# A change to a kernel

A Trainium2 kernel in raw Bass for eight cores. Each change is traced through the code before it is run; then its result is given, and at the end why.

## The inputs

From the reference program:

~~~python
kernel_name = 'mk_sandwich_d2_jaxref_1024_d2db8f'
~~~

The reference program's inputs, by name, type and shape, before any split over the cores:

~~~text
L0_attn_X: float32 [16, 2048, 1024]
L0_attn_Wq: float32 [1024, 1024]
L0_attn_bq: float32 [1024]
L0_attn_Wk: float32 [1024, 1024]
L0_attn_bk: float32 [1024]
L0_attn_Wv: float32 [1024, 1024]
L0_attn_bv: float32 [1024]
L0_ffn_W_r: float32 [1024, 1024]
L0_ffn_W_k: float32 [1024, 1024]
L0_ffn_W_v: float32 [1024, 1024]
L0_ffn_mu_r: float32 [1024]
L0_ffn_mu_k: float32 [1024]
L1_attn_Wq: float32 [1024, 1024]
L1_attn_Wk: float32 [1024, 1024]
L1_attn_Wv: float32 [1024, 1024]
L1_attn_Wpost: float32 [1024, 1024]
L1_ffn_w_gate: int32 [3072, 1024]
L1_ffn_w_up: int32 [3072, 1024]
L1_ffn_w_down: int32 [1024, 3072]
~~~

## The kernel

This version passes the check below. Parts that the changes do not touch are left out, as marked.

~~~python
import numpy as np
import concourse.bass as bass
import concourse.mybir as mybir
from concourse.bass_utils import run_bass_kernel_spmd
F32 = mybir.dt.float32
BF16 = mybir.dt.bfloat16
I32 = mybir.dt.int32
AF = mybir.ActivationFunctionType
ALU = mybir.AluOpType
AX = mybir.AxisListType
NSEQ = 2
S = 2048
D = 1024
DC = 8
NT = 16
NG = 4
TG = 512
HC = 24
# ... lines 19 to 24 stand in the diff
U = 0.22
class Waits:
    def __init__(self, eng):
        self.eng, self.top = eng, {}
    def wait_ge(self, sem, n):
        if n > self.top.get(sem.name, 0):
            self.eng.wait_ge(sem, n)
            self.top[sem.name] = n
class Tally:
    def __init__(self, nc, name):
        self.sem, self.n = nc.alloc_semaphore(name), 0
    def on(self, ins):
        ins.then_inc(self.sem, 1)
        self.n += 1
class Sems:
    def __init__(self, nc):
        one = nc.alloc_semaphore
        some = lambda name, n: [one(f"{name}{i}") for i in range(n)]
        self.mu, self.l0_bias = one("mu"), one("l0_bias")
        self.l0_w = {"wv": one("l0_wv"), "wqT": one("l0_wqT"), "wkT": one("l0_wkT")}
# ... lines 45 to 51 stand in the diff
        self.x2_in, self.x3_out = some("x2_in", 3), some("x3_out", 3)
        self.w_in, self.turned3 = some("w_in", NW), some("turned3", 2)
        self.z_in, self.out = some("z_in", 2), some("out", 2)
        self.const = one("const")
        self.a_agg, self.a_fac = one("a_agg"), one("a_fac")
        self.o_agg, self.o_fac = one("o_agg"), one("o_fac")
        self.b_agg, self.b_fac = one("b_agg"), one("b_fac")
        self.f_agg, self.f_fac = one("f_agg"), one("f_fac")
        self.c_agg, self.c_fac, self.c_kept = one("c_agg"), one("c_fac"), one("c_kept")
# ... lines 61 to 63 left out
        self.normed, self.turned = one("normed"), one("turned")
        self.flip_act, self.flip_dve = one("flip_act"), one("flip_dve")
        self.v0, self.v0_bias = one("v0"), one("v0_bias")
        self.m, self.m_act, self.m_dve = one("m"), one("m_act"), one("m_dve")
        self.bqk, self.mb, self.uw = one("bqk"), one("mb"), one("uw")
        self.g, self.g_ev, self.w0, self.cq = one("g"), one("g_ev"), one("w0"), one("cq")
        self.s, self.c4, self.e, self.em, self.rs = one("s"), one("c4"), one("e"), one("em"), one("rs")
        self.o_norm, self.x1 = one("o_norm"), one("x1")
        self.carry, self.mixk, self.mixr = one("carry"), one("mixk"), one("mixr")
# ... lines 73 to 85 stand in the diff
        self.up, self.hh, self.dn, self.dn_ev = one("up"), one("hh"), one("dn"), one("dn_ev")
        self.d_norm, self.z = one("d_norm"), one("z")
        self.t_parts, self.t_var, self.t_pow, self.t_by = (
            Tally(nc, "parts"), Tally(nc, "var"), Tally(nc, "pow"), Tally(nc, "by"))
        self.t_dve, self.t_pool = Tally(nc, "dve_step"), Tally(nc, "pool_step")
class Mem:
    def __init__(self, nc):
        self.nc = nc
        self.off = (nc.sbuf_base + 63) // 64 * 64
        sb = self.sb
# ... lines 96 to 100 left out
        self.ones = sb("ones", 64, BF16)
# ... lines 102 to 106 left out
        e0 = w0 + 96 * KB
        self.off = e0
# ... lines 109 to 114 left out
        self.off = w0
        self.wv0 = sb("a_wv", DC * D, BF16)
        self.mm = sb("a_m", DC * D, BF16)
# ... lines 118 to 120 left out
        self.off = o1
# ... lines 122 to 125 left out
        self.off = e1
# ... lines 127 to 138 left out
        assert self.off <= e2
        self.off = e2
        self.vp = [sb(f"a_vp{i}", D, F32) for i in range(8)]
        self.off = w0
        self.w = {nm: sb("b_" + nm, DC * D, BF16) for nm in ("wv", "fr", "wq", "wk", "fk", "fv")}
        self.off = e1
# ... lines 145 to 151 stand in the diff
        self.hx = sb("b_hx", DC * 520, BF16)
        self.hx3 = self.hx[:].rearrange("p (c s) -> p c s", s=520)
# ... lines 154 to 160 stand in the diff
        self.b_n = norm("b_pre")
# ... lines 162 to 182 stand in the diff
        self.cz = [sb(f"c_z{i}", D, F32) for i in range(2)]
        self.ot = [sb(f"c_o{i}", D, F32) for i in range(3)]
        self.ht = [sb(f"c_h{i}", D, BF16) for i in range(2)]
        self.cth = [sb(f"c_th{i}", TG, F32) for i in range(2)]
        self.p_n3, self.x3_n, self.d_n = norm("c_pop"), norm("c_pre"), norm("c_pof")
    def sb(self, name, cols, dt):
        size = cols * (4 if dt in (F32, I32) else 2)
        t = self.nc.alloc_sbuf_tensor_at(name, [128, cols], dt, offset=self.off)
        self.off += (size + 31) // 32 * 32
        assert self.off <= 229368, (name, self.off)
        return t
    def psum(self, ps, p_t, p_n):
# ... lines 195 to 200 stand in the diff
    return lambda a, n=1: t[:, j * 18 + a: j * 18 + a + n]
def stats(v, nc, sems, c, src):
    nc.vector.bn_stats(c(0, 6), src[:, 0:512])
    sems.t_parts.on(nc.vector.bn_stats(c(6, 6), src[:, 512:1024]))
    v.wait_ge(sems.t_parts.sem, sems.t_parts.n)
    return nc.vector.bn_aggr(c(12, 2), c(0, 12))
def factors(g, nc, M, sems, c, var, eps, by=None):
    sems.t_var.on(nc.gpsimd.tensor_scalar(c(14), var, eps, 1.0, op0=ALU.add, op1=ALU.mult))
    g.wait_ge(sems.t_var.sem, sems.t_var.n)
    sems.t_pow.on(nc.gpsimd.tensor_tensor(c(15), c(14), M.mhalf[:, 0:1], op=ALU.pow))
    g.wait_ge(sems.t_pow.sem, sems.t_pow.n)
    scale = c(15)
    if by is not None:
        sems.t_by.on(nc.gpsimd.tensor_tensor(c(14), c(15), by, op=ALU.mult))
        g.wait_ge(sems.t_by.sem, sems.t_by.n)
# ... lines 216 to 229 left out
def t2_free(w, P, sems, who):
    if who is None:
        return
    if who[0] == "kh":
# ... lines 234 to 242 stand in the diff
        G, is_q, p = who[1:]
        k, n = P.out_n["qk", G, is_q, p]
        w.wait_ge(sems.t2_out[k], n)
        if is_q or G == 7:
            w.wait_ge(sems.sq_dve, n_sq_dve(G, is_q, p))
        else:
            w.wait_ge(sems.sq_act, 4 * G + p + 1)
def pair_free(w, sems, who, i):
    if who is None:
        w.wait_ge(sems.e, 32)
        if i == 2:
            w.wait_ge(sems.v0_bias, 32)
# ... lines 255 to 260 left out
    elif who[0] == "v1":
        w.wait_ge(sems.v1_ev, who[1] + 1)
    else:
        G, is_q, p = who[1:]
# ... lines 265 to 299 left out
class Order:
    def __init__(self):
        self.steps, self.at = [], set()
        self.now, self.due, self.n, self.inside = 0.0, [], 0, False
    def put(self, *step):
        self.at.add(step)
        self.steps.append(step)
    def after(self, us, go):
        self.n += 1
        self.due.append((self.now + us, self.n, go))
        self.due.sort(key=lambda d: d[:2])
    def tick(self, us):
        self.now += us
        if not self.inside:
            self.inside = True
            while self.due and self.due[0][0] <= self.now:
                self.due.pop(0)[2]()
            self.inside = False
    def until(self, *step):
        while step not in self.at:
            self.due.pop(0)[2]()
    def drain(self):
        while self.due:
            self.due.pop(0)[2]()
class Plan(Order):
    def __init__(self):
        super().__init__()
        self.xa_in, self.xt_in = set(), set()
        self.turn_n = {}
        self.t2, self.t2_had, self.n_t2 = {}, [None] * 6, 0
        self.out_n, self.outs = {}, [0] * 6
        self.pair, self.pair_had, self.n_pair, self.solo = {}, [None] * 3, 0, False
        self.ab, self.ab_had, self.n_ab = {}, [None] * 2, 0
        self.ot, self.ot_had, self.n_ot = {}, [None] * 3, 0
        self.last_qk = None
        self.layer0()
        self.middle()
        self.last()
    def load_xa(self, n):
        if n >= 64 or n in self.xa_in:
            return
        if n >= 3:
            self.until("turn", *(("a", n - 3) if n - 3 < 32 else ("b", n - 35)))
# ... lines 343 to 346 left out
    def load_xt(self, n):
        if n >= 64 or n in self.xt_in:
            return
        if n >= 4:
            self.until(*(("x1_out", n - 4) if n - 4 < 32 else ("x2_out", n - 36)))
        if n >= 32:
            self.until("x1_out", n - 32)
        self.xt_in.add(n)
        self.put("xt", n)
    def take_t2(self, *who):
        n = self.n_t2
        self.n_t2 += 1
        k = n % 4 if n < 8 else (n - 8) % 6
        self.t2[who] = k, self.t2_had[k]
        self.t2_had[k] = who
        return k
    def store_t2(self, k, *who):
        self.outs[k] += 16
        self.out_n[who] = k, self.outs[k]
    def take_pair(self, *who):
        i = 2 if self.solo else self.n_pair % 3
        self.n_pair += 1
        self.pair[who] = i, self.pair_had[i]
# ... lines 370 to 374 left out
        self.ab[who] = bank, self.ab_had[bank]
# ... lines 376 to 384 left out
    def turn(self, kind, T, lag, used, before=None):
# ... lines 386 to 405 left out
        T = 4 * G + ti
# ... lines 407 to 427 left out
        for T in range(3):
            self.load_xa(T)
        self.put("l0_load")
        for T in range(8):
# ... lines 432 to 435 left out
        for T in range(5, 8):
# ... lines 437 to 449 left out
        for T in range(2):
            self.load_xt(T)
        for T in range(32):
# ... lines 453 to 465 left out
    def tile(self, T):
        G, ti = divmod(T, 4)
# ... lines 468 to 535 left out
    def f_tile(self, T):
        G = T // 4
# ... lines 538 to 560 left out
        def out():
            self.put("x2_out", T)
            self.after(12.0, lambda: self.load_xt(32 + T + 4))
        self.after(4.6, norm)
        self.tick(8 * U)
    def v_tile(self, T):
        self.until("flip", "c", T)
# ... lines 568 to 574 stand in the diff
        who = G, is_q, p
        for ti in range(4):
            self.until("flip", "c", 4 * G + ti)
        if self.solo and self.last_qk:
            self.until("qk_n", *self.last_qk)
        self.last_qk = who
        self.take_pair("qk", *who)
        self.put("qk", *who, 0)
        self.tick(8 * U)
# ... lines 584 to 593 left out
    def middle(self):
        self.put("middle")
        for G in range(8):
# ... lines 597 to 626 left out
            for p in range(4):
                self.qk(G, True, p)
                if p == 3 and G < 6:
                    self.until("flip", "b", 4 * G + 11)
                    self.mix("k", G + 2, 2.2)
            for p in range(4):
                self.qk(G, False, p)
            if G % 4 == 3:
                self.after(4.0, lambda s=G // 4: self.bound(s))
    def go(self, n):
        for _ in range(n):
# ... lines 638 to 652 stand in the diff
            cur = [n, n + 1] if n < 64 * NT else []
            for m in cur:
                self.until("total", m // NT // 8 // NG)
# ... lines 656 to 673 stand in the diff
        self.put("x2_in", T)
    def again(self, T):
        self.take_ot("again", T)
        self.until("x2_in", T)
        self.put("again", T)
    def w_post(self, T, nxt):
        def norm():
            self.put("p_norm", T)
            self.after(1.5, add)
# ... lines 683 to 693 left out
        for half in range(2):
# ... lines 695 to 718 left out
    def down(self, T):
# ... lines 720 to 729 left out
        for half in range(2):
            self.take_ab("down", T, half)
            for k in range(3):
                self.put("down", T, half, k)
                if k == 2 and half:
                    self.after(1.2, stat)
                self.tick(8 * U)
                yield 8 * U
    def ffn(self, G):
        if G >= 2:
            yield from self.down(4 * (G - 2))
# ... lines 741 to 747 stand in the diff
            yield from self.down(4 * (G - 2) + 1)
        if G <= 8:
            yield from self.w_post(4 * (G - 1), True)
            yield from self.w_post(4 * (G - 1) + 1, True)
# ... lines 752 to 777 left out
        for G in range(1, 10):
# ... lines 779 to 792 left out
def pe_program(nc, M, sems, P):
    pe = Waits(nc.tensor)
    mm, S_ = nc.tensor.matmul, sems
# ... lines 796 to 800 left out
    def rows(out, act, at, width, w, half, n=DC):
        for dc in range(n):
            ins = mm(out, act[:, dc * width + at: dc * width + at + 128],
                     w[:, dc * D + half * 512: dc * D + (half + 1) * 512], start=(dc == 0), stop=(dc == n - 1))
        return ins
    n_w = 0
    n_done = {"wp": 0}
    for step, *k in P.steps:
# ... lines 809 to 821 left out
        elif step == "v0":
# ... lines 823 to 829 left out
            elif T > 8 or T >= 3:
                pe.wait_ge(S_.v0_bias, T if T > 8 else T - 2)
# ... lines 832 to 838 left out
        elif step == "m":
            n, = k
            dc, half = divmod(n, 2)
# ... lines 842 to 844 left out
            if n < 4:
                pe.wait_ge(S_.v0_bias, 7 + b // 2)
# ... lines 847 to 856 left out
        elif step == "mb":
# ... lines 858 to 868 left out
            mm(M.p_n[:, 16:17], M.onesf[:], M.bbs[:, 1:2], start=True, stop=True).then_inc(S_.mb, 1)
        elif step == "g":
# ... lines 871 to 875 left out
            pe.wait_ge(S_.v0_bias, 8)
# ... lines 877 to 883 left out
            chunk(M.gb[b], M.mm, oc, M.h0[s][:, gi * TG:], S).then_inc(S_.g, 1)
# ... lines 885 to 896 left out
        elif step == "s":
            T, = k
            G, ti = divmod(T, 4)
# ... lines 900 to 914 left out
        elif step == "kh":
# ... lines 916 to 921 left out
            chunk(M.p_n[:], M.w["fk"], oc, M.xk, TG).then_inc(S_.fk, 1)
# ... lines 923 to 954 left out
        elif step == "v1":
# ... lines 956 to 962 left out
            if h:
                ins.then_inc(S_.v1, 1)
        elif step == "qk":
# ... lines 966 to 973 left out
            if h:
                ins.then_inc(S_.qk, 1)
# ... lines 976 to 996 left out
        elif step == "total":
# ... lines 998 to 1001 left out
            mm(out[:, 0:8], M.onesf[:], M.nx[:, 16:24], start=True, stop=True).then_inc(S_.total, 1)
        elif step == "score":
            n, = k
            J, tc = divmod(n, NT)
            pe.wait_ge(S_.kvq[J % NK], 48 * (J // NK + 1))
            if n >= 2:
                pe.wait_ge(S_.exp, n - 1)
# ... lines 1009 to 1012 left out
            mm(bank[:, 0:512], k_[0:64, tc * 128:(tc + 1) * 128], q_[0:64, :],
               start=True, stop=True, tile_position=(0, 0))
            mm(bank[:, 512:1024], k_[64:128, tc * 128:(tc + 1) * 128], q_[64:128, :],
               start=True, stop=True, tile_position=(64, 0)).then_inc(S_.score, 1)
        elif step == "weigh":
            n, = k
            J, tc = divmod(n, NT)
            if n == 0:
                pe.wait_ge(S_.nrm_max, 28)
                turned(pe, S_, P, "c", 31)
# ... lines 1023 to 1047 stand in the diff
            for q in range(4):
                T = 4 * (n // HC) + q
                pe.wait_ge(S_.turned3[T % 2], 16 * (T // 2 + 1))
            ab_free(pe, S_, P.ab["gate", n][1])
            for dc in range(DC):
                ins = mm(M.ab[0], M.wg[n % NW][:, dc * 128:(dc + 1) * 128], M.h3[:, dc * TG:(dc + 1) * TG],
# ... lines 1054 to 1062 left out
        elif step == "down":
            T, half, part = k
# ... lines 1065 to 1069 left out
            for hc in range(8 * part, 8 * part + 8):
                wd, at = (M.wd[0], hc) if hc < 16 else (M.wd[1], hc - 16)
# ... lines 1072 to 1076 left out
def act_program(nc, M, sems, P):
    act = Waits(nc.scalar)
    do, S_ = nc.scalar.activation, sems
    for step, *k in P.steps:
        if step == "turn":
# ... lines 1082 to 1087 left out
            if kind == "a":
                src = M.xa[T % 3]
                act.wait_ge(S_.xa_in[T % 3], 16 * (T // 3 + 1))
            elif kind == "b":
                src = M.xa[(32 + T) % 3]
                act.wait_ge(S_.xa_in[(32 + T) % 3], 16 * ((32 + T) // 3 + 1))
            else:
                src = M.xt[(32 + T) % 4]
                act.wait_ge(S_.x2, T + 1)
            c = place(t, T)
            do(M.h[n % 2][:], src[:], AF.Identity, scale=c(15), bias=c(17)).then_inc(S_.normed, 1)
        elif step == "flip":
            kind, T = k
            n = P.turn_n[kind, T]
            if n < 8:
                act.wait_ge(S_.turned, n + 1)
                do(M.h0[0][:].rearrange("p (c s) -> p c s", s=S)[:, :, T * 128:(T + 1) * 128],
                   M.p_t[:].rearrange("p (c d) -> p c d", d=128), AF.Identity).then_inc(S_.flip_act, 1)
        elif step == "m":
            n, = k
            dc, half = divmod(n, 2)
            if n % 2:
                act.wait_ge(S_.m, n + 1)
                do(M.mm[:, dc * D + half * 512: dc * D + (half + 1) * 512], M.ps[:, n % 4 * 512:(n % 4 + 1) * 512],
                   AF.Identity).then_inc(S_.m_act, 1)
# ... lines 1113 to 1121 left out
        elif step == "e":
            T, = k
            ncols, c = (T % NT + 1) * 128, att_rows(M, T)
            G, ti = divmod(T, 4)
# ... lines 1126 to 1128 left out
            do(c(4), c(2), AF.Exp, bias=M.cq[:, (G % 2) * 4 + ti: (G % 2) * 4 + ti + 1]).then_inc(S_.em, 1)
        elif step == "o_norm":
# ... lines 1131 to 1134 left out
            do(o[:], o[:], AF.Identity, scale=c(14), bias=c(17)).then_inc(S_.o_norm, 1)
        elif step == "kh":
            oc, = k
            at, who = P.t2["kh", oc]
            act.wait_ge(S_.fk, oc + 1)
            t2_free(act, P, S_, who)
            do(M.t2[at][:, 0:TG], M.p_n[:], AF.Relu).then_inc(S_.relu, 1)
# ... lines 1142 to 1144 left out
        elif step == "k":
            G, p, h = k
            if h:
                at, who = P.t2["k", G, p]
                act.wait_ge(S_.fk, n_keys(G, p))
                t2_free(act, P, S_, who)
                do(M.t2[at][:], M.pair[P.pair["k", G, p][0]], AF.Relu).then_inc(S_.relu, 1)
        elif step == "r":
            T, h = k
            if h:
# ... lines 1155 to 1157 left out
                do(M.th[:], M.pair[P.pair["r", T][0]], AF.Tanh, scale=0.5).then_inc(S_.tanh, 1)
        elif step == "f_norm":
            T, = k
            o, c = M.o[(24 + T) % 3], place(M.f_n, T)
            act.wait_ge(S_.f_fac, T + 1)
            do(o[:], o[:], AF.Identity, scale=c(15), bias=c(17)).then_inc(S_.f_norm, 1)
# ... lines 1164 to 1173 stand in the diff
                at, who = P.t2["q1", G, is_q, p]
                act.wait_ge(S_.qk, n_qk(G, is_q, p))
                t2_free(act, P, S_, who)
                do(M.t2[at][:], M.pair[P.pair["qk", G, is_q, p][0]], AF.Identity).then_inc(S_.q_act, 1)
        elif step == "qk_sq":
            G, is_q, p = k
            if not is_q and G < 7:
                at, who = P.t2["q2", G, is_q, p]
                act.wait_ge(S_.k_dve, n_k_dve(G, is_q, p))
                t2_free(act, P, S_, who)
                do(M.t2[at][:], M.t2[P.t2["q1", G, is_q, p][0]][:], AF.Square).then_inc(S_.sq_act, 1)
        elif step == "prefetch":
            act.wait_ge(S_.fv, 32)
            act.wait_ge(S_.r, 32)
        elif step == "score":
            n, = k
            J, tc = divmod(n, NT)
# ... lines 1191 to 1206 stand in the diff
            act.wait_ge(S_.x2_in[T % 3], 16 * (T // 3 + 1))
            act.wait_ge(S_.c_kept, T + 1)
            ot_free(act, S_, who)
            do(M.ot[at][:], M.cx[T % 3][:], AF.Identity, scale=M.ab2[:, 2 * T: 2 * T + 1],
               bias=M.ab2[:, 2 * T + 1: 2 * T + 2]).then_inc(S_.again, 1)
        elif step == "p_norm":
# ... lines 1213 to 1215 left out
            do(o[:], o[:], AF.Identity, scale=c(15), bias=c(17)).then_inc(S_.p_norm, 1)
        elif step == "h3":
# ... lines 1218 to 1223 left out
            do(M.ht[T % 2][:], M.cx[T % 3][:], AF.Identity, scale=c(15), bias=c(17)).then_inc(S_.h3, 1)
        elif step == "gate":
# ... lines 1226 to 1229 left out
            do(M.cth[n % 2][:], M.ab[0], AF.Tanh, scale=1.0 / 254).then_inc(S_.tanh3, 1)
        elif step == "down":
            T, half, part = k
            if part == 2:
                at, who = P.ot["down", T]
                act.wait_ge(S_.dn, 2 * T + half + 1)
                ot_free(act, S_, who)
                do(M.ot[at][:, half * 512:(half + 1) * 512], M.ab[P.ab["down", T, half][0]],
                   AF.Identity).then_inc(S_.dn_ev, 1)
        elif step == "d_norm":
# ... lines 1240 to 1242 left out
            do(o[:], o[:], AF.Identity, scale=c(15), bias=c(17)).then_inc(S_.d_norm, 1)
def dve_program(nc, M, sems, P):
    v = Waits(nc.vector)
    e, S_, step_done = nc.vector, sems, sems.t_dve
    for step, *k in P.steps:
# ... lines 1248 to 1253 left out
        elif step == "o_stat":
            T, = k
            v.wait_ge(S_.v0_bias, T + 1)
# ... lines 1257 to 1290 left out
        elif step == "flip":
# ... lines 1292 to 1296 left out
            G, ti = divmod(T, 4)
            if kind == "a":
                dst = M.h0[s][:].rearrange("p (c s) -> p c s", s=S)[:, :, i * 128:(i + 1) * 128]
                if s:
                    v.wait_ge(S_.mb, 1)
            elif kind == "b":
                dst = M.hx3[:, :, 8 + ti * 128: 8 + (ti + 1) * 128]
# ... lines 1304 to 1312 left out
            else:
                dst = M.h2[:].rearrange("p (c s) -> p c s", s=TG)[:, :, ti * 128:(ti + 1) * 128]
                if G:
                    v.wait_ge(S_.qk, 8 * G)
            v.wait_ge(S_.turned, n + 1)
            e.tensor_copy(dst, M.p_t[:].rearrange("p (c d) -> p c d", d=128)).then_inc(S_.flip_dve, 1)
        elif step == "v0_bias":
# ... lines 1320 to 1325 left out
            e.tensor_tensor(o[:], M.pair[T % 3 if T < 8 else 2], M.bvb[:], op=ALU.add).then_inc(S_.v0_bias, 1)
        elif step == "bqk":
# ... lines 1328 to 1330 left out
            v.wait_ge(step_done.sem, step_done.n)
            e.tensor_reduce(M.bbs[:, 1:2], M.bpr[:], axis=AX.X, op=ALU.add).then_inc(S_.bqk, 1)
        elif step == "m":
            n, = k
            dc, half = divmod(n, 2)
# ... lines 1336 to 1339 left out
        elif step == "mb":
# ... lines 1341 to 1343 left out
            e.tensor_copy(M.bbs[:, 0:1], M.p_n[:, 16:17]).then_inc(S_.uw, 1)
        elif step == "w":
# ... lines 1346 to 1352 left out
            e.tensor_scalar(M.cq[:, 8 + (G % 2) * 4: 8 + (G % 2) * 4 + 4], M.p_n[:, 0:4], M.bbs[:, 0:1], 1.0 / 32,
                            op0=ALU.add, op1=ALU.mult).then_inc(S_.cq, 1)
        elif step == "s_max":
            T, = k
            G, ti = divmod(T, 4)
# ... lines 1358 to 1365 left out
            v.wait_ge(step_done.sem, step_done.n)
            step_done.on(e.tensor_reduce(c(1), M.ps[:, 0:ncols], axis=AX.X, op=ALU.max))
            v.wait_ge(step_done.sem, step_done.n)
            e.tensor_scalar(c(2), c(1), -1.0 / 32, M.cq[:, 8 + (G % 2) * 4 + ti: 8 + (G % 2) * 4 + ti + 1],
                            op0=ALU.mult, op1=ALU.min).then_inc(S_.c4, 1)
        elif step == "sums":
# ... lines 1372 to 1375 left out
            v.wait_ge(step_done.sem, step_done.n)
            e.reciprocal(c(7), c(5)).then_inc(S_.rs, 1)
# ... lines 1378 to 1380 left out
        elif step == "mix":
# ... lines 1382 to 1391 left out
            base, dst = (8, M.xk) if which == "k" else (0, M.xr)
# ... lines 1393 to 1395 left out
            v.wait_ge(step_done.sem, step_done.n)
            e.scalar_tensor_tensor(dst[:, c * TG:(c + 1) * TG], d[:], M.mu[:, base + c: base + c + 1], hp,
                                   op0=ALU.mult, op1=ALU.add).then_inc(S_.mixk if which == "k" else S_.mixr, 1)
        elif step == "kh":
# ... lines 1400 to 1402 left out
            e.tensor_tensor(M.ka[:, oc * TG:(oc + 1) * TG], t[:, 0:TG], t[:, 0:TG], op=ALU.mult).then_inc(S_.ka, 1)
        elif step == "k_sq":
# ... lines 1405 to 1408 left out
            e.tensor_tensor(M.ka[:, 2 * p * TG:(2 * p + 2) * TG], t[:], t[:], op=ALU.mult).then_inc(S_.ka, 1)
        elif step == "fv":
            T, h = k
            if h:
# ... lines 1413 to 1416 left out
                e.scalar_tensor_tensor(o[:], M.th[:], 1.0, M.pair[P.pair["fv", T][0]], op0=ALU.add,
                                       op1=ALU.mult).then_inc(S_.fo, 1)
# ... lines 1419 to 1422 left out
        elif step == "qk":
            G, is_q, p, h = k
            if h and not (is_q and G < 7):
                at, who = P.t2["q1", G, is_q, p]
                v.wait_ge(S_.qk, n_qk(G, is_q, p))
                t2_free(v, P, S_, who)
                e.tensor_scalar(M.t2[at][:], M.pair[P.pair["qk", G, is_q, p][0]], 1.0 if is_q else 0.125, None,
                                op0=ALU.mult).then_inc(S_.k_dve, 1)
        elif step == "qk_sq":
            G, is_q, p = k
            if is_q or G == 7:
                at, who = P.t2["q2", G, is_q, p]
# ... lines 1435 to 1440 left out
                e.tensor_tensor(M.t2[at][:], q[:], q[:], op=ALU.mult).then_inc(S_.sq_dve, 1)
        elif step == "qk_n":
# ... lines 1443 to 1449 left out
            elif p % 2:
                v.wait_ge(S_.nrm, n_qk(G, is_q, p))
                e.tensor_reduce(M.nq[:, col: col + 1], M.p_n[:], axis=AX.X, op=ALU.max).then_inc(S_.nrm_max, 1)
        elif step == "bound":
# ... lines 1454 to 1457 left out
            v.wait_ge(step_done.sem, step_done.n)
            e.tensor_tensor(M.nx[:, 4:6], M.nx[:, 0:2], M.nx[:, 2:4], op=ALU.mult).then_inc(S_.bprod, 1)
        elif step == "spread":
# ... lines 1461 to 1463 left out
            for b in range(2):
                ins = e.tensor_scalar(M.nx[:, 16 + 4 * b: 20 + 4 * b], M.sel8[:, 4 * b: 4 * b + 4],
                                      M.nx[:, 6 + b: 7 + b], -1.0, op0=ALU.mult, op1=ALU.mult)
            ins.then_inc(S_.spread, 1)
        elif step == "total":
            s, = k
            v.wait_ge(S_.total, s + 1)
            out = M.pair[2] if s else M.p_n
            e.tensor_copy(M.negm[:, s * 8:(s + 1) * 8], out[:, 0:8]).then_inc(S_.negm, 1)
        elif step == "prefetch":
            v.wait_ge(S_.fv, 32)
# ... lines 1475 to 1507 stand in the diff
            v.wait_ge(S_.wp, 2 * T + half + 1)
            v.wait_ge(S_.again, T + 1)
            e.tensor_tensor(o[:, half * 512:(half + 1) * 512], M.ab[P.ab["wp", T, half][0]],
                            o[:, half * 512:(half + 1) * 512], op=ALU.add).then_inc(S_.wp_ev, 1)
        elif step == "gate":
            n, = k
            v.wait_ge(S_.tanh3, n + 1)
            e.scalar_tensor_tensor(M.cth[n % 2][:], M.cth[n % 2][:], 1.0, M.ab[0], op0=ALU.add,
                                   op1=ALU.mult).then_inc(S_.gate_ev, 1)
        elif step == "up":
# ... lines 1518 to 1523 left out
            e.tensor_tensor(M.hh[:, hc * TG:(hc + 1) * TG], M.cth[n % 2][:], M.ab[1],
                            op=ALU.mult).then_inc(S_.hh, 1)
def pool_program(nc, M, sems, P, W, SCR):
    g = Waits(nc.gpsimd)
    e, S_, step_done = nc.gpsimd, sems, sems.t_pool
    step_done.on(e.memset(M.ident[:], 0.0))
    g.wait_ge(step_done.sem, step_done.n)
# ... lines 1531 to 1533 left out
    g.wait_ge(step_done.sem, step_done.n)
# ... lines 1535 to 1537 left out
    g.wait_ge(step_done.sem, step_done.n)
# ... lines 1539 to 1548 left out
    for step, *k in P.steps:
# ... lines 1550 to 1554 left out
        elif step == "o_root":
# ... lines 1556 to 1560 left out
            g.wait_ge(step_done.sem, step_done.n)
            step_done.on(e.tensor_scalar(c(11), c(13), c(10), c(10), op0=ALU.mult, op1=ALU.mult))
            g.wait_ge(step_done.sem, step_done.n)
# ... lines 1564 to 1631 left out
        elif step == "l0_load":
            for nm, src, dst in (("wv", W["l0_wv"], M.wv0), ("wqT", W["l0_wqT"], M.wqT), ("wkT", W["l0_wkT"], M.wkT)):
                e.dma_start(out=dst[:].rearrange("p (c d) -> p c d", d=D),
                            in_=src.rearrange("(c p) d -> p c d", p=128)).then_inc(S_.l0_w[nm], 16)
        elif step == "load":
# ... lines 1637 to 1644 left out
            src = W[{"fk": "f0_wkT", "fv": "f0_wvT", "fr": "f0_wrT", "wv": "l1_wv", "wq": "l1_wq", "wk": "l1_wk"}[nm]]
            e.dma_start(out=M.w[nm][:, c * D:(c + 1) * D], in_=src[c * 128:(c + 1) * 128, :]).then_inc(S_.w[nm], 16)
        elif step == "cast":
            n, = k
            nm, hc = ("wg", "wu")[n % 2], n // 2 * 2
            e.dma_start(out=SCR[nm][hc:hc + 2], in_=W["f1_" + nm][hc:hc + 2]).then_inc(S_.cast, 16)
# ... lines 1651 to 1656 stand in the diff
            g.wait_ge(S_.negm, 2)
            g.wait_ge(S_.normed, 96)
            g.wait_ge(S_.flip_dve, 88)
            e.dma_start(out=M.wp[:].rearrange("p (c d) -> p c d", d=D),
                        in_=W["l1_wp"].rearrange("(c p) d -> p c d", p=128)).then_inc(S_.wp_in, 16)
            for c in range(6):
                dst, at = (M.wd[0], c * 4 * D) if c < 4 else (M.wd[1], (c - 4) * 4 * D)
                e.dma_start(out=dst[:, at: at + 4 * D],
                            in_=W["f1_wd"][:, c * 4 * D:(c + 1) * 4 * D]).then_inc(S_.wd_in, 16)
def sp_program(nc, M, sems, P, W, SCR):
    sp = Waits(nc.sync)
    go, S_ = nc.sync.dma_start, sems
    tile = lambda of, T: of[T // NT, (T % NT) * 128:(T % NT + 1) * 128, :]
    for step, *k in P.steps:
        if step == "open":
            go(out=M.mu[:], in_=W["f0_mu"]).then_inc(S_.mu, 16)
        elif step == "l0_load":
            go(out=M.bqk[:], in_=W["l0_bqk"]).then_inc(S_.l0_bias, 16)
            go(out=M.bvb[:], in_=W["l0_bvb"]).then_inc(S_.l0_bias, 16)
        elif step == "xa":
            n, = k
            if n >= 3:
                was = ("a", n - 3) if n < 35 else ("b", n - 35)
                sp.wait_ge(S_.normed, P.turn_n[was] + 1)
            if n >= 32:
                sp.wait_ge(S_.x1_out[n % 4], 16 * ((n - 32) // 4 + 1))
            go(out=M.xa[n % 3][:], in_=tile(W["x"] if n < 32 else SCR["x1"], n % 32)).then_inc(S_.xa_in[n % 3], 16)
        elif step == "xt":
            n, = k
            if 4 <= n < 36:
                sp.wait_ge(S_.x1_out[n % 4], 16 * ((n - 4) // 4 + 1))
            elif n >= 36:
                sp.wait_ge(S_.x2_out[n % 4], 16 * ((n - 36) // 4 + 1))
            if n >= 32:
                sp.wait_ge(S_.x1_out[n % 4], 16 * ((n - 32) // 4 + 1))
            go(out=M.xt[n % 4][:], in_=tile(W["x"] if n < 32 else SCR["x1"], n % 32)).then_inc(S_.xt_in[n % 4], 16)
        elif step == "x1_out":
            T, = k
            sp.wait_ge(S_.x1, T + 1)
            go(out=tile(SCR["x1"], T), in_=M.xt[T % 4][:]).then_inc(S_.x1_out[T % 4], 16)
        elif step == "middle":
            sp.wait_ge(S_.s, 32)
            sp.wait_ge(S_.e, 32)
        elif step == "x2_out":
            T, = k
            sp.wait_ge(S_.x2, T + 1)
            sp.wait_ge(S_.normed, P.turn_n["c", T] + 1)
            go(out=tile(SCR["x2"], T), in_=M.xt[(32 + T) % 4][:]).then_inc(S_.x2_out[T % 4], 16)
        elif step == "v1":
            T, h = k
# ... lines 1707 to 1715 stand in the diff
                s, gi = divmod(G, NG)
                if is_q and G < 7:
                    sp.wait_ge(S_.q_act, n_q_act(G, p))
                else:
                    sp.wait_ge(S_.k_dve, n_k_dve(G, is_q, p))
                if is_q:
                    out = SCR["q"][s, gi, 2 * p: 2 * p + 2].rearrange("c p t -> p c t")
                else:
                    out = SCR["k"][s, 2 * p: 2 * p + 2].rearrange("c p t -> p c t")[:, :, gi * TG:(gi + 1) * TG]
                at = P.out_n["qk", G, is_q, p][0]
                go(out=out, in_=M.t2[at][:].rearrange("p (c t) -> p c t", t=TG)).then_inc(S_.t2_out[at], 16)
        elif step == "prefetch":
            sp.wait_ge(S_.fv, 32)
            sp.wait_ge(S_.r, 32)
        elif step == "kvq":
# ... lines 1731 to 1742 stand in the diff
        elif step == "last":
            sp.wait_ge(S_.negm, 2)
            sp.wait_ge(S_.normed, 96)
# ... lines 1746 to 1753 stand in the diff
                sp.wait_ge(S_.h3, T - 2)
                sp.wait_ge(S_.x3_out[T % 3], 16 * (T // 3))
            go(out=M.cx[T % 3][:], in_=tile(SCR["x2"], T)).then_inc(S_.x2_in[T % 3], 16)
        elif step == "w_in":
            n, = k
            if n >= NW:
                sp.wait_ge(S_.up, n - NW + 1)
            sp.wait_ge(S_.cast, 16 * HC)
            go(out=M.wg[n % NW][:], in_=SCR["wg"][n % HC]).then_inc(S_.w_in[n % NW], 16)
            go(out=M.wu[n % NW][:], in_=SCR["wu"][n % HC]).then_inc(S_.w_in[n % NW], 16)
        elif step == "x3_out":
            T, = k
            sp.wait_ge(S_.x3, T + 1)
            go(out=tile(SCR["x3"], T), in_=M.cx[T % 3][:]).then_inc(S_.x3_out[T % 3], 16)
        elif step == "h3":
            T, = k
            G, ti = divmod(T, 4)
            sp.wait_ge(S_.h3, T + 1)
            if G:
                sp.wait_ge(S_.up, HC * G)
            dst = M.h3[:].rearrange("p (c s) -> p c s", s=TG)[:, :, ti * 128:(ti + 1) * 128]
            nc.sync.dma_start_transpose(out=dst, in_=M.ht[T % 2][:]).then_inc(S_.turned3[T % 2], 16)
        elif step == "z_in":
            T, = k
            if T >= 2:
                sp.wait_ge(S_.out[T % 2], 16 * (T // 2))
            sp.wait_ge(S_.x3_out[T % 3], 16 * (T // 3 + 1))
            go(out=M.cz[T % 2][:], in_=tile(SCR["x3"], T)).then_inc(S_.z_in[T % 2], 16)
        elif step == "z":
            T, = k
            sp.wait_ge(S_.z, T + 1)
            go(out=tile(W["out"], T), in_=M.cz[T % 2][:]).then_inc(S_.out[T % 2], 16)
    for at in range(2):
        sp.wait_ge(S_.out[at], 256)
def build_program():
    nc = bass.Bass("TRN2", target_bir_lowering=False)
    W = {}
    for nm, shp, dt in [
        ("x", [NSEQ, S, D], F32),
# ... lines 1793 to 1796 left out
        ("f1_wg", [HC, 128, D], I32), ("f1_wu", [HC, 128, D], I32), ("f1_wd", [128, HC * D], I32),
    ]:
        W[nm] = nc.dram_tensor(nm, shp, dt, kind="ExternalInput").ap()
    W["out"] = nc.dram_tensor("out", [NSEQ, S, D], F32, kind="ExternalOutput").ap()
# ... lines 1801 to 1807 stand in the diff
    P = Plan()
    sems = Sems(nc)
    M = Mem(nc)
    with nc.psum_tensor("ps", [128, 3 * 1024], F32) as ps, nc.psum_tensor("p_t", [128, D], BF16) as p_t, \
            nc.psum_tensor("p_n", [128, 512], F32) as p_n:
        M.psum(ps, p_t, p_n)
# ... lines 1814 to 1816 left out
        pool_program(nc, M, sems, P, W, SCR)
        sp_program(nc, M, sems, P, W, SCR)
# ... lines 1819 to 1837 left out
    for nm, src in (("f1_wg", "L1_ffn_w_gate"), ("f1_wu", "L1_ffn_w_up")):
# ... lines 1839 to 1846 left out
~~~

## The check

Each version is built for the chip and then run in the instruction-level simulator with its race detector on. The run must end, and the outputs must be finite and agree with the reference within bounds. A version can fail by a data race, a semaphore race, a deadlock, NaN or inf, wrong values, a read of memory that it has not written, or a refusal by the build. The simulator fills memory that was never written with NaN and refuses most reads of bytes that still belong to an earlier tile.

## Change 1, to the kernel above

~~~diff
--- before.py
+++ after.py
@@ -19,6 +19,8 @@
 NK = 3
 NW = 3
 RING = 8
+NH = 16
+VW = 65
 EPS = 1e-5
 SILU_EPS = EPS * (2.0 * 127.0 ** 3) ** 2
 KB = 1024
@@ -45,7 +47,7 @@
         self.w = {nm: one("w_" + nm) for nm in ("fk", "fv", "fr", "wv", "wq", "wk")}
         self.xa_in, self.xt_in = some("xa_in", 3), some("xt_in", 4)
         self.x1_out, self.x2_out = some("x1_out", 4), some("x2_out", 4)
-        self.t2_out = some("t2_out", 6)
+        self.t2_out, self.v_out = some("t2_out", 6), some("v_out", 2)
         self.cast = one("cast")
         self.kvq = some("kvq", NK)
         self.wp_in, self.wd_in = one("wp_in"), one("wd_in")
@@ -73,13 +75,13 @@
         self.fk, self.relu, self.ka = one("fk"), one("relu"), one("ka")
         self.r, self.tanh, self.fv, self.fo = one("r"), one("tanh"), one("fv"), one("fo")
         self.f_norm, self.x2 = one("f_norm"), one("x2")
-        self.v1, self.v1_ev = one("v1"), one("v1_ev")
+        self.v1, self.v1_ev, self.v_ones = one("v1"), one("v1_ev"), one("v_ones")
         self.qk, self.q_act, self.k_dve = one("qk"), one("q_act"), one("k_dve")
         self.sq_dve, self.sq_act, self.nrm, self.nrm_max = one("sq_dve"), one("sq_act"), one("nrm"), one("nrm_max")
         self.bprod, self.broot, self.spread, self.total, self.negm = (
             one("bprod"), one("broot"), one("spread"), one("total"), one("negm"))
-        self.score, self.exp, self.sum = one("score"), one("exp"), one("sum")
-        self.fin, self.fin_mul = one("fin"), one("fin_mul")
+        self.score, self.exp, self.weigh, self.fin = one("score"), one("exp"), one("weigh"), one("fin")
+        self.a_turned = some("a_turned", 4)
         self.gelu, self.again, self.wp, self.wp_ev = one("gelu"), one("again"), one("wp"), one("wp_ev")
         self.p_norm, self.x3, self.h3 = one("p_norm"), one("x3"), one("h3")
         self.gate, self.tanh3, self.gate_ev = one("gate"), one("tanh3"), one("gate_ev")
@@ -145,7 +147,8 @@
         self.xr = sb("b_xr", DC * TG, BF16)
         self.h2 = sb("b_h2", DC * TG, BF16)
         self.th = sb("b_th", D, F32)
-        vs = [sb(f"b_vs{i}", D, BF16) for i in range(2)]
+        self.vs = [sb(f"b_vs{i}", NH * VW, BF16) for i in range(2)]
+        t2 = [sb(f"b_t{i}", D, BF16) for i in range(4, 6)]
         self.f_n, self.c_n = norm("b_post"), norm("b_pre2")
         assert self.off <= e2
         self.off = e2
@@ -154,7 +157,7 @@
         self.xk = sb("b_xk", DC * TG, BF16)
         self.ka = sb("b_ka", DC * TG, BF16)
         self.dd = [sb(f"b_d{i}", TG, BF16) for i in range(2)]
-        self.t2 = [sb(f"b_t{i}", D, BF16) for i in range(4)] + vs
+        self.t2 = [sb(f"b_t{i}", D, BF16) for i in range(4)] + t2
         self.mu = sb("b_mu", 16, F32)
         self.nq = sb("b_nq", 2 * 16, F32)
         self.nx = sb("b_nx", 32, F32)
@@ -162,21 +165,21 @@
         self.off = w0
         self.wp = sb("c_wp", DC * D, BF16)
         self.qb = [sb(f"c_q{i}", TG, BF16) for i in range(NK)]
-        self.sums = sb("c_sums", TG, F32)
-        self.pvs = sb("c_pvs", TG, F32)
-        self.rows = sb("c_rows", 256, F32)
-        aa0 = sb("c_a0", DC * TG, BF16)
+        self.inv = sb("c_inv", 8, F32)
+        self.ar = sb("c_ar", 4 * D, BF16)
+        pt = [sb(f"c_pt{i}", 1024, BF16) for i in range(2)]
         assert self.off <= w0 + 32 * KB
         self.off = w0 + 32 * KB
         wd0 = sb("c_wd0", 16 * D, BF16)
         self.kb = [sb(f"c_k{i}", S, BF16) for i in range(NK)]
-        self.vb = [sb(f"c_v{i}", S, BF16) for i in range(NK)]
-        self.pt = [sb(f"c_pt{i}", 1024, BF16) for i in range(4)]
-        assert self.off == e0
+        self.vb = [sb(f"c_v{i}", NT * 2 * VW, BF16) for i in range(NK)]
+        self.pt = pt + [sb(f"c_pt{i}", 1024, BF16) for i in range(2, 4)]
+        assert self.off <= e0
+        self.off = e0
         self.wd = [wd0, sb("c_wd1", 8 * D, BF16)]
         self.hh = sb("c_hh", HC * TG, BF16)
         self.h3 = sb("c_h3", DC * TG, BF16)
-        self.aa = [aa0, sb("c_a1", DC * TG, BF16)]
+        self.aa = sb("c_a", DC * TG, BF16)
         self.wg = [sb(f"c_wg{i}", D, BF16) for i in range(NW)]
         self.wu = [sb(f"c_wu{i}", D, BF16) for i in range(NW)]
         self.cx = [sb(f"c_x{i}", D, F32) for i in range(3)]
@@ -195,6 +198,7 @@
         self.ps, self.p_t, self.p_n = ps, p_t, p_n
         self.pair = [ps[:, i * 1024:(i + 1) * 1024] for i in range(3)]
         self.ab = [ps[:, 2048 + b * 512: 2560 + b * 512] for b in range(2)]
+        self.acc = [p_t[:].bitcast(F32), p_n[:]]
         self.gb = [p_n[:], ps[:, 2048:2560], ps[:, 2560:3072]]
 def place(t, k):
     j = k % RING
@@ -234,9 +238,6 @@
         w.wait_ge(sems.ka, who[1] + 1)
     elif who[0] == "k":
         w.wait_ge(sems.ka, n_keys(*who[1:]))
-    elif who[0] == "v1":
-        k, n = P.out_n[who]
-        w.wait_ge(sems.t2_out[k], n)
     elif who[0] == "q2":
         w.wait_ge(sems.nrm, n_qk(*who[1:]))
     else:
@@ -568,7 +569,6 @@
         self.take_pair("v1", T)
         self.put("v1", T, 0)
         self.tick(8 * U)
-        self.store_t2(self.take_t2("v1", T), "v1", T)
         self.put("v1", T, 1)
         self.tick(8 * U)
     def qk(self, G, is_q, p):
@@ -638,15 +638,11 @@
             next(self.att)
             self.n_att += 1
     def finish(self, J):
-        if J:
-            self.until("fin_mul", J - 1)
         self.put("fin", J)
         if J + NK < 64:
             self.put("kvq", J + NK)
-        for h in range(2):
-            self.after(2.5 + 2.0 * h, lambda h=h: self.put("fin_inv", J, h))
-            self.after(6.5 + 2.0 * h, lambda h=h: self.put("fin_rows", J, h))
-        self.after(10.5, lambda: self.put("fin_mul", J))
+        if J % 8 == 7:
+            self.after(2.5, lambda: self.put("gelu", J // 8))
     def attention(self):
         prev = []
         for n in range(0, 64 * NT + 2, 2):
@@ -656,18 +652,11 @@
                 self.put("score", m)
             for m in prev:
                 self.put("weigh", m)
-            for m in prev:
-                self.put("sum", m)
                 if m % NT == NT - 1:
                     self.finish(m // NT)
             prev = cur
-            self.tick(1.5 if cur else 1.0)
+            self.tick(1.25 if cur else 0.6)
             yield
-    def gelu(self, G):
-        for c in range(4):
-            self.until("fin_mul", 8 * G + 2 * c)
-            self.until("fin_mul", 8 * G + 2 * c + 1)
-        self.put("gelu", G)
     def load_x2(self, T):
         if T >= 3:
             self.until("h3", T - 3)
@@ -741,7 +730,7 @@
         if G <= 8:
             if G == 1:
                 yield 12.0
-            self.gelu(G - 1)
+            self.until("gelu", G - 1)
             self.again(4 * (G - 1))
             yield 6.0 if G == 1 else -48 * U
         if G >= 2:
@@ -1023,25 +1012,20 @@
             elif tc == 0:
                 pe.wait_ge(S_.fin, J)
             pe.wait_ge(S_.exp, n + 1)
-            v_, p, p_o = M.vb[J % NK], M.pt[n % 4], M.p_t[:].bitcast(F32)
+            v_, p = M.vb[J % NK], M.pt[n % 4]
             for hd in range(2):
-                mm(p_o[hd * 64:(hd + 1) * 64, :], v_[:, tc * 128 + hd * 64: tc * 128 + (hd + 1) * 64],
-                   p[:, hd * 512:(hd + 1) * 512], start=(tc == 0), stop=(tc == NT - 1), skip_group_check=True,
-                   tile_position=(0, hd * 64))
-        elif step == "sum":
-            n, = k
-            tc, p = n % NT, M.pt[n % 4]
-            for qd in range(4):
-                ins = mm(M.p_n[qd * 32:(qd + 1) * 32, 0:256], M.ones[:, 0:32], p[:, qd * 256:(qd + 1) * 256],
-                         start=(tc == 0), stop=(tc == NT - 1), skip_group_check=True, tile_position=(0, qd * 32))
-            ins.then_inc(S_.sum, 1)
+                for q in range(4):
+                    ins = mm(M.acc[hd][:, q * 128: q * 128 + VW], p[:, hd * 512 + q * 128: hd * 512 + (q + 1) * 128],
+                             v_[:, (2 * tc + hd) * VW: (2 * tc + hd + 1) * VW], start=(tc == 0 and q == 0),
+                             stop=(tc == NT - 1), skip_group_check=True)
+            ins.then_inc(S_.weigh, 1)
         elif step == "wp":
             T, half = k
             b, who = P.ab["wp", T, half]
             ab_free(pe, S_, who)
-            pe.wait_ge(S_.gelu, T // 4 + 1)
+            pe.wait_ge(S_.a_turned[T % 4], 16 * (T // 4 + 1))
             pe.wait_ge(S_.wp_in, 16)
-            rows(M.ab[b], M.aa[T // 4 % 2], T % 4 * 128, TG, M.wp, half).then_inc(S_.wp, 1)
+            rows(M.ab[b], M.aa, T % 4 * 128, TG, M.wp, half).then_inc(S_.wp, 1)
         elif step == "gate":
             n, = k
             pe.wait_ge(S_.w_in[n % NW], 32 * (n // NW + 1))
@@ -1164,10 +1148,12 @@
         elif step == "v1":
             T, h = k
             if h:
-                at, who = P.t2["v1", T]
                 act.wait_ge(S_.v1, T + 1)
-                t2_free(act, P, S_, who)
-                do(M.t2[at][:], M.pair[P.pair["v1", T][0]], AF.Identity).then_inc(S_.v1_ev, 1)
+                act.wait_ge(S_.v_ones, 1)
+                if T >= 2:
+                    act.wait_ge(S_.v_out[T % 2], 16 * (T // 2))
+                do(M.vs[T % 2][:].rearrange("p (h e) -> p h e", e=VW)[:, :, 0:64],
+                   M.pair[P.pair["v1", T][0]].rearrange("p (h e) -> p h e", e=64), AF.Identity).then_inc(S_.v1_ev, 1)
         elif step == "qk":
             G, is_q, p, h = k
             if h and is_q and G < 7:
@@ -1191,16 +1177,15 @@
             at = J // 8 // NG * 8 + J % 8
             act.wait_ge(S_.score, n + 1)
             if n >= 4:
-                act.wait_ge(S_.sum, n - 3)
+                act.wait_ge(S_.weigh, n - 3)
             act.wait_ge(S_.negm, J // 8 // NG + 1)
             do(M.pt[n % 4][:], M.pair[n % 2], AF.Exp, bias=M.negm[:, at:at + 1]).then_inc(S_.exp, 1)
         elif step == "gelu":
             G, = k
-            act.wait_ge(S_.fin_mul, 8 * G + 8)
-            for c in range(4):
-                a = M.aa[G % 2][:, c * 1024:(c + 1) * 1024]
-                ins = do(a, a, AF.Gelu)
-            ins.then_inc(S_.gelu, 1)
+            act.wait_ge(S_.fin, 8 * G + 8)
+            for ti in range(4):
+                a = M.ar[:, ti * D:(ti + 1) * D]
+                do(a, a, AF.Gelu).then_inc(S_.gelu, 1)
         elif step == "again":
             T, = k
             at, who = P.ot["again", T]
@@ -1475,33 +1460,22 @@
             v.wait_ge(S_.r, 32)
         elif step == "fin":
             J, = k
-            v.wait_ge(S_.sum, NT * (J + 1))
+            G, pc = divmod(J, 8)
+            v.wait_ge(S_.weigh, NT * (J + 1))
             if J:
-                v.wait_ge(S_.fin_mul, J)
-            e.tensor_copy(M.rows[:], M.p_n[:, 0:256])
-            e.tensor_copy(M.pvs[:], M.p_t[:].bitcast(F32)).then_inc(S_.fin, 1)
-        elif step == "fin_inv":
-            J, h = k
-            v.wait_ge(S_.fin, J + 1)
-            part = M.rows[:, h * 128:(h + 1) * 128]
-            step_done.on(e.reciprocal(part, part))
-        elif step == "fin_rows":
-            J, hd = k
-            v.wait_ge(step_done.sem, step_done.n)
-            for half in range(2):
-                src = M.rows[hd * 64 + half * 32: hd * 64 + half * 32 + 32, :]
-                for r in range(2):
-                    ins = e.tensor_copy(M.sums[hd * 64 + r * 32: hd * 64 + r * 32 + 32, half * 256:(half + 1) * 256],
-                                        src)
-            step_done.on(ins)
-        elif step == "fin_mul":
-            J, = k
-            G, pc = divmod(J, 8)
-            v.wait_ge(step_done.sem, step_done.n)
-            if G >= 2:
-                v.wait_ge(S_.wp, 8 * (G - 2) + 8)
-            e.tensor_tensor(M.aa[G % 2][:, pc * TG:(pc + 1) * TG], M.pvs[:], M.sums[:],
-                            op=ALU.mult).then_inc(S_.fin_mul, 1)
+                v.wait_ge(S_.fin, J)
+            if G and pc == 0:
+                for ti in range(4):
+                    v.wait_ge(S_.a_turned[ti], 16 * G)
+            for hd in range(2):
+                acc = M.acc[hd].rearrange("p (q e) -> p q e", e=128)
+                inv = M.inv[:, 4 * hd: 4 * hd + 4].unsqueeze(2)
+                step_done.on(e.reciprocal(inv, acc[:, :, 64:65]))
+                v.wait_ge(step_done.sem, step_done.n)
+                at = (2 * pc + hd) * 64
+                ins = e.tensor_tensor(M.ar[:].rearrange("p (q f) -> p q f", f=D)[:, :, at: at + 64],
+                                      acc[:, :, 0:64], inv.to_broadcast([128, 4, 64]), op=ALU.mult)
+            ins.then_inc(S_.fin, 1)
         elif step == "wp":
             T, half = k
             o = M.ot[P.ot["again", T][0]]
@@ -1651,6 +1625,10 @@
         elif step == "middle":
             g.wait_ge(S_.s, 32)
             g.wait_ge(S_.e, 32)
+            g.wait_ge(S_.v0_bias, 32)
+            for i in range(2):
+                ins = e.memset(M.vs[i][:].rearrange("p (h e) -> p h e", e=VW)[:, :, 64:65], 1.0)
+            ins.then_inc(S_.v_ones, 1)
         elif step == "last":
             g.wait_ge(S_.v1, 32)
             g.wait_ge(S_.qk, 64)
@@ -1707,9 +1685,8 @@
             if h:
                 s, i = divmod(T, NT)
                 sp.wait_ge(S_.v1_ev, T + 1)
-                at = P.out_n["v1", T][0]
-                go(out=SCR["v"][s].rearrange("c p (t e) -> p c t e", e=128)[:, :, i, :],
-                   in_=M.t2[at][:].rearrange("p (c e) -> p c e", e=128)).then_inc(S_.t2_out[at], 16)
+                go(out=SCR["v"][s].rearrange("c p (t e) -> p c t e", e=2 * VW)[:, :, i, :],
+                   in_=M.vs[T % 2][:].rearrange("p (c e) -> p c e", e=2 * VW)).then_inc(S_.v_out[T % 2], 16)
         elif step == "qk":
             G, is_q, p, h = k
             if h:
@@ -1731,12 +1708,13 @@
             J, = k
             G, pc = divmod(J, 8)
             s, gi = divmod(G, NG)
-            for who in [("qk", G, True, pc // 2), ("v1", 16 * s + 15), ("v1", 16 * s + 14)] + [
-                    ("qk", 4 * s + g4, False, pc // 2) for g4 in range(4)]:
+            for i in range(2):
+                sp.wait_ge(S_.v_out[i], 16 * 8 * (s + 1))
+            for who in [("qk", G, True, pc // 2)] + [("qk", 4 * s + g4, False, pc // 2) for g4 in range(4)]:
                 at, n = P.out_n[who]
                 sp.wait_ge(S_.t2_out[at], n)
             if J >= NK:
-                sp.wait_ge(S_.sum, NT * (J - NK + 1))
+                sp.wait_ge(S_.weigh, NT * (J - NK + 1))
             go(out=M.qb[J % NK][:], in_=SCR["q"][s, gi, pc]).then_inc(S_.kvq[J % NK], 16)
             go(out=M.kb[J % NK][:], in_=SCR["k"][s, pc]).then_inc(S_.kvq[J % NK], 16)
             go(out=M.vb[J % NK][:], in_=SCR["v"][s, pc]).then_inc(S_.kvq[J % NK], 16)
@@ -1746,8 +1724,18 @@
             sp.wait_ge(S_.flip_dve, 88)
             for at in range(6):
                 sp.wait_ge(S_.t2_out[at], P.outs[at])
+            for i in range(2):
+                sp.wait_ge(S_.v_out[i], 256)
             for q in range(4):
                 sp.wait_ge(S_.x2_out[q], 128)
+        elif step == "gelu":
+            G, = k
+            if G:
+                sp.wait_ge(S_.wp, 8 * G)
+            for ti in range(4):
+                sp.wait_ge(S_.gelu, 4 * G + ti + 1)
+                dst = M.aa[:].rearrange("p (c s) -> p c s", s=TG)[:, :, ti * 128:(ti + 1) * 128]
+                nc.sync.dma_start_transpose(out=dst, in_=M.ar[:, ti * D:(ti + 1) * D]).then_inc(S_.a_turned[ti], 16)
         elif step == "x2_in":
             T, = k
             if T >= 3:
@@ -1801,7 +1789,7 @@
     SCR = {}
     for nm, shp, dt in [
         ("x1", [NSEQ, S, D], F32), ("x2", [NSEQ, S, D], F32), ("x3", [NSEQ, S, D], F32),
-        ("q", [NSEQ, NG, DC, 128, TG], BF16), ("k", [NSEQ, DC, 128, S], BF16), ("v", [NSEQ, DC, 128, S], BF16),
+        ("q", [NSEQ, NG, DC, 128, TG], BF16), ("k", [NSEQ, DC, 128, S], BF16), ("v", [NSEQ, DC, 128, NT * 2 * VW], BF16),
         ("wg", [HC, 128, D], BF16), ("wu", [HC, 128, D], BF16),
     ]:
         SCR[nm] = nc.dram_tensor("s_" + nm, shp, dt, kind="Internal").ap()
~~~

### Trace

1. Hunks in order.
 - Constants `NH = 16`, `VW = 65`.
 - Semaphores: `v_out` x2, `v_ones`, `weigh` and `a_turned` x4 come in; `sum` and `fin_mul` go.
 - Phase B memory: `vs` becomes two tiles of 1040 bf16, and `t2[4:6]` gets its own bytes.
 - Phase C memory: `inv`, `ar`, moved `pt`, `vb` of 2080 columns, one `aa`.
 - PSUM: `acc = [p_t as F32, p_n]`.
 - Plan: v1 leaves the t2 ring; `finish` and `attention` are shorter; `gelu` is put in `finish`.
 - PE: `weigh` has probabilities stationary and V plus a ones column moving; `sum` is gone; `wp` waits on `a_turned`.
 - ACT: v1 evacuation, exp wait, gelu on `ar`.
 - DVE: `fin` divides and writes `ar`.
 - Pool: ones columns. SP: v store, kvq waits, `last`, four transposes per group. DRAM `v` is widened.

2. Phase C space. From `w0`: wp 16384, qb 3072, inv 32, ar 8192, pt 4096, total 31776, under 32768. From `w0 + 32 KB`: wd0 32768, kb 12288, vb 3 x 4160 = 12480, pt 4096, total 61632, under the 65536 left to `e0`. `self.off = e0` then restores the old base, and `aa` lands where `c_a1` was. Phase B's e1 part grows by 4160 bytes before `assert self.off <= e2`; its total is left out.

3. Do the moved tiles hit live phase B weights? The six weights are 16 KB each: wv, fr, wq, wk, fk, fv. qb, inv, ar, pt0 and pt1 lie at 16384..31776, all in `fr`. kb, vb, pt2 and pt3 lie at 64 KB and above, in fk and fv. The `prefetch` steps on ACT, DVE and SP wait `fv >= 32` and `r >= 32`, and fk precedes fv's use. No new tile lies on wv, wq or wk, which v1 and qk still read.

4. V store. For T=0 ACT waits `v_ones >= 1` and writes columns 0..63 of each 65; Pool wrote column 64. For T=2 it waits `v_out[0] >= 16`, for T=31 `v_out[1] >= 240`, so one store is in flight per semaphore. SP waits `v1_ev >= T + 1`, which carries the Pool memset through ACT. 16 x 65 = 1040 = 8 x 130 matches `(c e)`. `kvq` waits 128 on both parities for s=0 and 256 for s=1, 8 tiles per parity each time.

5. Pool memsets: two, with the increment on the second. Each Q7 core takes them in sequence, and completion of the second needs writes drained on all eight. Is the memset too early for layer-0 data beneath `vs`? It waits `s >= 32`, `e >= 32` and the newly added `v0_bias >= 32`. The layer-0 layout at e1 is left out, so no collision can be shown; the added wait covers the last readers of the v0 products and of `bvb`.

6. t2 ring. kh takes n=0..7 on slots 0..3, then six slots rotate. A qk takes q1 and q2, so reuse comes three qk steps later, as before. Removing v1 leaves no `("v1", ...)` owner, which matches the deleted branch in `t2_free`. `kvq` no longer looks up `out_n["v1", ...]`.

7. Accumulation. Head 0 uses p_t, head 1 p_n: separate 2 KiB banks, each 512 fp32. q=0..3 write columns 0..64, 128..192, 256..320, 384..448. `start=(tc == 0 and q == 0)`. Could the lone start lose q=1..3? The Trainium skill's PSUM page says a first matmul clears bits over the whole bank on the quadrants written, and a later group's first matmul then finds clear bits and overwrites, provided columns are disjoint. All 128 partitions are written and the columns are disjoint. tc=1..15 add. That idiom holds.

8. Bank handover. `weigh` at J=1, tc=0 waits `fin >= 1`; for J=63 it waits 63. DVE at J waits `weigh >= 16(J+1)`, incremented by the last matmul (hd=1, q=3); the skill's TensorE page has matmuls completing in program order. At n=0 PE still waits `nrm_max >= 28` and the turns through c 31, freeing p_n and p_t; the s=0 `total` in p_n is read before `negm`, which exp awaits. exp n=4 waits `weigh >= 1`, which frees pt[0]; n=1023 waits 1020.

9. `fin` operands. Reciprocal reads PSUM [128,4,1] and writes SBUF fp32; the multiply has one PSUM tensor and one SBUF broadcast, so only one input is from PSUM. `step_done` separates the pair, and `fin >= J` protects `inv` from the next J. Column 64 is the exponent sum. `at = (2 * pc + hd) * 64` reproduces the old feature order.

10. `ar` and `aa`. G=0: `fin >= 8`, four ACT gelus, four SP transposes. J=8 waits `a_turned[ti] >= 16` before overwriting `ar`, so its source has been read. Transpose G=1 waits `wp >= 8`, freeing the single `aa`. `wp` for T waits `16 * (T // 4 + 1)`. The transposed layout is the same as `h3`'s, and both transpose sets issue from SP, a single stream.

11. Could the single `aa` deadlock? SP at `gelu` G waits for all `wp` of group G-1. Those sit in `ffn(G)`, before the gates of that group, whose h3 tiles they feed. `gelu` G is put only 2.5 after the group's 64th attention step. J=8's `fin` is eight ticks, 10.0, after J=7's, so `gelu` precedes it in the plan. `ffn` calls `until("gelu", G - 1)`, which drains the pending put, also for G=8. The interleaving loop is left out; the printed parts show no cycle.

12. Weighing. The riskiest new access is the DVE overwrite of `ar` at pc=0, closed by `v.wait_ge(S_.a_turned[ti], 16 * G)`. Residual risks are the hidden e1 overlap under the early memset, the hidden interleave behind SP's `wp` wait, and the e2 assertion. No fault follows from the printed lines; the forecast is a pass.

Verdict before the run: it passes the check (chance of passing: 77 in 100).

### Result

The version passed the check. It also gave the right result on a Trainium2 chip.

## Why change 1 passed

A near version failed with a data race:

~~~text
RaceCondition: Single-core race (core 0)
WRITE(b_vs1_103) without proper synchronization with prior op READ(a_bv_74) which is DVE instruction #504, but this WRITE is only synchronized with DVE instructions through #502.
Prior Instruction I-30726 : DVE TensorTensor out=[dt.float32@r_o2_61_set:[[1024, 128], [1, 1024]]] in=[dt.float32@ps_set+2048:[[3072, 128], [1, 1024]], dt.float32@a_bv_74_set:[[1024, 128], [1, 1024]]] op=AluOpType.add  update:S[v0_bias]++1
Current Instruction I-35233 :  PL Memset out=[dt.bfloat16@b_vs1_103_set+64:[[1040, 128], [65, 16]]] mode=Const constant=16256  update:S[v_ones]++1
~~~

From that version to this one:

~~~diff
--- before.py
+++ after.py
@@ -149,4 +149,5 @@
         self.th = sb("b_th", D, F32)
         self.vs = [sb(f"b_vs{i}", NH * VW, BF16) for i in range(2)]
+        t2 = [sb(f"b_t{i}", D, BF16) for i in range(4, 6)]
         self.f_n, self.c_n = norm("b_post"), norm("b_pre2")
         assert self.off <= e2
@@ -157,5 +158,5 @@
         self.ka = sb("b_ka", DC * TG, BF16)
         self.dd = [sb(f"b_d{i}", TG, BF16) for i in range(2)]
-        self.t2 = [sb(f"b_t{i}", D, BF16) for i in range(4)]
+        self.t2 = [sb(f"b_t{i}", D, BF16) for i in range(4)] + t2
         self.mu = sb("b_mu", 16, F32)
         self.nq = sb("b_nq", 2 * 16, F32)
@@ -327,6 +328,6 @@
         self.xa_in, self.xt_in = set(), set()
         self.turn_n = {}
-        self.t2, self.t2_had, self.n_t2 = {}, [None] * 4, 0
-        self.out_n, self.outs = {}, [0] * 4
+        self.t2, self.t2_had, self.n_t2 = {}, [None] * 6, 0
+        self.out_n, self.outs = {}, [0] * 6
         self.pair, self.pair_had, self.n_pair, self.solo = {}, [None] * 3, 0, False
         self.ab, self.ab_had, self.n_ab = {}, [None] * 2, 0
@@ -357,5 +358,5 @@
         n = self.n_t2
         self.n_t2 += 1
-        k = n % 4
+        k = n % 4 if n < 8 else (n - 8) % 6
         self.t2[who] = k, self.t2_had[k]
         self.t2_had[k] = who
@@ -1625,4 +1626,5 @@
             g.wait_ge(S_.s, 32)
             g.wait_ge(S_.e, 32)
+            g.wait_ge(S_.v0_bias, 32)
             for i in range(2):
                 ins = e.memset(M.vs[i][:].rearrange("p (h e) -> p h e", e=VW)[:, :, 64:65], 1.0)
@@ -1721,5 +1723,5 @@
             sp.wait_ge(S_.normed, 96)
             sp.wait_ge(S_.flip_dve, 88)
-            for at in range(4):
+            for at in range(6):
                 sp.wait_ge(S_.t2_out[at], P.outs[at])
             for i in range(2):
~~~

The place where this could most easily have broken is the early Pool write in `middle`: the memset of column 64 in each `M.vs[i]`. The near version's message shows that one of these tiles shares SBUF bytes with a layer-0 tensor: it sets the Pool memset of `b_vs1_103` against a DVE read of `a_bv_74`. That read belongs to the `v0_bias` add, `M.bvb[:], op=ALU.add).then_inc(S_.v0_bias, 1)`, as its `update:S[v0_bias]++1` shows.

In `middle`, the near version had only `g.wait_ge(S_.s, 32)` and `g.wait_ge(S_.e, 32)` before the memset. By the message, Pool was then ordered behind DVE only through #502, while the read is #504. Neither wait is on DVE's own count of bias adds.

This version adds `g.wait_ge(S_.v0_bias, 32)`. All 32 adds must then have finished reading `bvb` before column 64 is written. ACT's later writes of columns 0 to 63 follow through `act.wait_ge(S_.v_ones, 1)`, and the store follows through `v1_ev`.

The deciding rule comes from the message and the code: a write into reused bytes needs a wait that covers the last read by another engine. The overlapping addresses themselves are left out of the printed layout.

The trace in hindsight. The forecast was right. Step 5 decided it: it found the added wait and named `bvb`, though it could not show the overlap because the layer-0 layout at e1 is left out. The near run's message shows it. Step 12 still ranked the overwrite of `ar` as riskiest and kept the memset as a residual risk.

Step 6 overstates: "reuse comes three qk steps later, as before". That holds only inside an unbroken run of qk steps, because `P.t2["k", G, p]` also takes slots; before the change, `self.take_t2("v1", T)` did too.

The pass settles the open doubts of steps 2, 11 and 12 for the simulator: the e2 assertion holds and the interleaving does not deadlock. Step 11 rested partly on left-out lines. The correct chip run is separate evidence for this version; no chip run of the near version is shown.

To carry over. When a change adds an early write into a tile placed over an older phase's memory, find every engine that last read or wrote those bytes and check for a wait covering its final access; waits on other engines' later-looking steps may stop short of it.
